# First version of a hand-synchronised, three-stage software pipeline over 32 samples: adapter with residual layer norm, then a per-sample linear layer with residual

A Trainium2 kernel in raw Bass, reviewed for correctness before it was run.

## The reference

~~~python
import numpy as np
import jax
import jax.numpy as jnp
def _softmax(x, axis=-1):
    return jax.nn.softmax(x, axis=axis)
def _gelu(x):
    return jax.nn.gelu(x, approximate=True)
def _silu(x):
    return jax.nn.silu(x)
def _sigmoid(x):
    return jax.nn.sigmoid(x)
def _layernorm(x, axis=-1, eps=1e-05):
    m = jnp.mean(x, axis=axis, keepdims=True)
    v = jnp.var(x, axis=axis, keepdims=True)
    return (x - m) / jnp.sqrt(v + eps)
def _scatter_add(tgt, idx, src, axis=0):
    return tgt.at[idx].add(src)
def _segment_sum(src, seg, n):
    return jax.ops.segment_sum(src, seg, n)
kernel_name = 'mk_cond_resid_d2_seqx_r2_25264b'
def setup_inputs(seed: int=0):
    np.random.seed(seed)
    _w = jnp.asarray
    def _rec_inputs():
        import jax
        import jax.numpy as jnp
        _rk = jax.random.key(seed)
        x = -7.109e-05 + 0.9999 * jax.random.normal(jax.random.fold_in(_rk, 1), (32, 512, 512), jnp.float32)
        _lenS = 512 - jax.random.randint(jax.random.fold_in(_rk, 7), (32,), 0, max(1, 512 // 4) + 1, jnp.int32)
        _lenS2 = 512 - jax.random.randint(jax.random.fold_in(_rk, 8), (32,), 0, max(1, 512 // 4) + 1, jnp.int32)
        itok_B_0_8 = jax.random.randint(jax.random.fold_in(_rk, 11), (32,), 0, 9, jnp.int32)
        itok_B_0_30 = jax.random.randint(jax.random.fold_in(_rk, 12), (32,), 0, 31, jnp.int32)
        return (x, itok_B_0_8, itok_B_0_30)
    x, itok_B_0_8, itok_B_0_30 = _rec_inputs()
    def _L0_cond_setup():
        import jax, jax.numpy as jnp
        import numpy as np
        LN_EPS = 1e-05
        key = jax.random.key(seed)
        ks = jax.random.split(key, 8)
        B, S, H, A, L = (32, 1024, 512, 128, 10)
        return {'hidden_states': jax.random.normal(ks[0], (B, S, H), dtype=jnp.float32), 'language_ids': jax.random.randint(ks[1], (B,), 0, L, dtype=jnp.int64), 'W1': jax.random.normal(ks[2], (L, H, A), dtype=jnp.float32) * (1.0 / np.sqrt(H)), 'b1': jnp.zeros((L, A), dtype=jnp.float32), 'W2': jax.random.normal(ks[3], (L, A, H), dtype=jnp.float32) * (1.0 / np.sqrt(A)), 'b2': jnp.zeros((L, H), dtype=jnp.float32), 'gamma': jnp.ones((L, H), dtype=jnp.float32), 'beta': jnp.zeros((L, H), dtype=jnp.float32)}
    _L0_cond_all = _L0_cond_setup()
    _L0_cond_in = {k: v for k, v in _L0_cond_all.items() if k in ('W1', 'b1', 'W2', 'b2', 'gamma', 'beta')}
    del _L0_cond_all
    def _L1_cond_setup():
        import jax, jax.numpy as jnp
        import numpy as np
        C, I, O = (32, 512, 512)
        B, T = (64, 256)
        key = jax.random.key(seed)
        kx, kc, kw, kb = jax.random.split(key, 4)
        x = jax.random.normal(kx, (B, T, I), dtype=jnp.float32)
        cat_ids = jax.random.randint(kc, (B,), 0, C)
        W = 0.02 * jax.random.normal(kw, (C, I, O), dtype=jnp.float32)
        b = jnp.zeros((C, O), dtype=jnp.float32)
        return {'x': x, 'cat_ids': cat_ids, 'W': W, 'b': b}
    _L1_cond_all = _L1_cond_setup()
    _L1_cond_in = {k: v for k, v in _L1_cond_all.items() if k in ('W', 'b')}
    del _L1_cond_all
    return {'x': x, 'itok_B_0_8': itok_B_0_8, 'itok_B_0_30': itok_B_0_30, 'L0_cond_W1': _L0_cond_in['W1'], 'L0_cond_b1': _L0_cond_in['b1'], 'L0_cond_W2': _L0_cond_in['W2'], 'L0_cond_b2': _L0_cond_in['b2'], 'L0_cond_gamma': _L0_cond_in['gamma'], 'L0_cond_beta': _L0_cond_in['beta'], 'L1_cond_W': _L1_cond_in['W'], 'L1_cond_b': _L1_cond_in['b']}
def reference(x, itok_B_0_8, itok_B_0_30, L0_cond_W1, L0_cond_b1, L0_cond_W2, L0_cond_b2, L0_cond_gamma, L0_cond_beta, L1_cond_W, L1_cond_b):
    import jax
    import jax.numpy as jnp
    def _L0_cond_ref(hidden_states, language_ids, W1, b1, W2, b2, gamma, beta):
        import jax, jax.numpy as jnp
        import numpy as np
        LN_EPS = 1e-05
        w1 = W1[language_ids]
        w2 = W2[language_ids]
        h = jnp.einsum('bsh,bha->bsa', hidden_states, w1) + b1[language_ids][:, None, :]
        h = jax.nn.relu(h)
        adapted = jnp.einsum('bsa,bah->bsh', h, w2) + b2[language_ids][:, None, :]
        x = hidden_states + adapted
        mean = jnp.mean(x, axis=-1, keepdims=True)
        var = jnp.mean(jnp.square(x - mean), axis=-1, keepdims=True)
        normed = (x - mean) * jax.lax.rsqrt(var + LN_EPS)
        return normed * gamma[language_ids][:, None, :] + beta[language_ids][:, None, :]
    def _L1_cond_ref(x, cat_ids, W, b):
        import jax, jax.numpy as jnp
        import numpy as np
        C, I, O = (32, 512, 512)
        B, T = (64, 256)
        selected_W = W[cat_ids]
        selected_b = b[cat_ids]
        if x.ndim == 2:
            return jnp.einsum('bi,bio->bo', x, selected_W) + selected_b
        return jnp.einsum('bti,bio->bto', x, selected_W) + selected_b[:, None, :]
    x = x + _L0_cond_ref(x, itok_B_0_8, L0_cond_W1, L0_cond_b1, L0_cond_W2, L0_cond_b2, L0_cond_gamma, L0_cond_beta)
    x = x + _L1_cond_ref(x, itok_B_0_30, L1_cond_W, L1_cond_b)
    return x
_drawn_inputs = setup_inputs
def setup_inputs(seed=0):
    import zlib
    import numpy as np
    out = dict(_drawn_inputs(seed))
    spreads = {'L0_cond_b1': (0.0, 0.1),
     'L0_cond_b2': (0.0, 0.1),
     'L0_cond_gamma': (1.0, 0.2),
     'L0_cond_beta': (0.0, 0.1),
     'L1_cond_b': (0.0, 0.1)}
    factors = {}
    for name, (base, spread) in spreads.items():
        noise = np.random.default_rng([zlib.crc32(name.encode()), seed]).standard_normal(out[name].shape)
        drawn = base * np.exp(spread * noise) if base else spread * noise
        out[name] = jnp.asarray(drawn.astype(out[name].dtype))
    for name, factor in factors.items():
        out[name] = (out[name] * factor).astype(out[name].dtype)
    return out
~~~

## The kernel

A first version; none has passed the check yet.

The kernel works on three samples at once: the adapter of sample k, the normalisation and transpose of sample k-1, and the conditional linear layer of sample k-2. Each of the five engines runs its own loop, and monotonic semaphores order them. Matrix products use float32r operands split into high and low parts, with three matmuls per product, to keep close to fp32 accuracy. The second residual is folded into the weights by adding an identity to the diagonal blocks of W, and gamma, beta and b1 come from a table transposed once at the start.

~~~python
import concourse.bass as bass
from concourse import mybir
from contextlib import ExitStack
class Step:
    def __init__(self, h, p):
        self.h, self.p = h, p
    def sample(self, back):
        return 2 * self.h + (self.p - back)
    def pairs(self, back):
        return self.h + (self.p - back) // 2
    def count(self, per, back, more):
        return (2 * per) * self.h + (per * (self.p - back) + more)
    def since(self, k):
        return 2 * self.h + self.p >= k if isinstance(self.h, int) else k <= 2
def adapter_then_conditional_linear(nc, x, lang_ids, cat_ids, W1, b1, W2, b2, gamma, beta, W, b, out):
    F32 = mybir.dt.float32
    F32R = mybir.dt.float32r
    I32 = mybir.dt.int32
    ALU = mybir.AluOpType
    ACT = mybir.ActivationFunctionType
    S, T, H = x.shape
    L, _, A = W1.shape
    G = W.shape[0]
    P = 128
    NT = T // P
    NC = H // P
    NP = 2 * NC + 1
    EPS = 1e-5
    assert A == P and NT == 4 and NC == 4 and S % 2 == 0
    x_rows = x.rearrange("s (p t) h -> s p t h", t=NT)
    out_rows = out.rearrange("s (p t) h -> s p t h", t=NT)
    w1_rows = W1.rearrange("l (c p) a -> l p c a", p=P)
    w_rows = W.rearrange("g (c p) o -> g p c o", p=P)
    ctx = ExitStack()
    with ctx:
        def sb(name, shape, dt=F32):
            return ctx.enter_context(nc.sbuf_tensor(name, shape, dt))
        def bank(name):
            return ctx.enter_context(nc.psum_tensor(name, [P, 512], F32))
        def sem(name):
            return ctx.enter_context(nc.semaphore(name))
        x_tok = [sb(f"x_tok{i}", [P, NT, H]) for i in range(2)]
        w1_raw = [sb(f"w1_raw{i}", [P, NC, A]) for i in range(2)]
        w2_raw = [sb(f"w2_raw{i}", [P, H]) for i in range(2)]
        w_raw = [sb(f"w_raw{i}", [P, NC, H]) for i in range(2)]
        b2_bc = [sb(f"b2_bc{i}", [P, H]) for i in range(2)]
        b_bc = [sb(f"b_bc{i}", [P, H]) for i in range(2)]
        params = [sb(f"params{i}", [P, NP]) for i in range(2)]
        xT_hi = sb("xT_hi", [P, NC, T], F32R)
        xT_lo = sb("xT_lo", [P, NC, T], F32R)
        xT_beta = [sb(f"xT_beta{i}", [P, NC, T]) for i in range(2)]
        w1_hi = sb("w1_hi", [P, NC, A], F32R)
        w1_lo = sb("w1_lo", [P, NC, A], F32R)
        w2_hi = sb("w2_hi", [P, H], F32R)
        w2_lo = sb("w2_lo", [P, H], F32R)
        hT_hi = sb("hT_hi", [P, T], F32R)
        hT_lo = sb("hT_lo", [P, T], F32R)
        y = sb("y", [P, NT, H])
        square = sb("square", [P, H])
        y_sum = sb("y_sum", [P, NT])
        neg_mean = sb("neg_mean", [P, NT])
        sq_sum = sb("sq_sum", [P, NT])
        std = sb("std", [P, NT])
        r0 = sb("r0", [P, NT])
        var_eps = sb("var_eps", [P, NT])
        newton = sb("newton", [P, NT])
        newton2 = sb("newton2", [P, NT])
        rstd = sb("rstd", [P, NT])
        neg_mean_rstd = sb("neg_mean_rstd", [P, NT])
        norm = sb("norm", [P, NT, H])
        x1T_hi = [sb(f"x1T_hi{i}", [P, NC, T], F32R) for i in range(2)]
        x1T_lo = [sb(f"x1T_lo{i}", [P, NC, T], F32R) for i in range(2)]
        w_hi = [sb(f"w_hi{i}", [P, NC, H], F32R) for i in range(2)]
        w_lo = [sb(f"w_lo{i}", [P, NC, H], F32R) for i in range(2)]
        out_half = [sb(f"out_half{i}", [P, NT // 2, H]) for i in range(2)]
        ident = sb("ident", [P, P])
        eps = sb("eps", [P, 1])
        ids = sb("ids", [1, 2, S], I32)
        param_rows = sb("param_rows", [L * NP, P])
        param_table = sb("param_table", [P, L, NP])
        x_bank = [bank(f"x_bank{i}") for i in range(2)]
        n_bank = [bank(f"n_bank{i}") for i in range(2)]
        d_bank = [bank(f"d_bank{i}") for i in range(2)]
        o_bank = [bank(f"o_bank{i}") for i in range(2)]
        setup_in = sem("setup_in")
        x_in = [sem(f"x_in{i}") for i in range(2)]
        adapter_in = [sem(f"adapter_in{i}") for i in range(2)]
        w_in = [sem(f"w_in{i}") for i in range(2)]
        b_in = [sem(f"b_in{i}") for i in range(2)]
        stored = [sem(f"stored{i}") for i in range(2)]
        table_turned = sem("table_turned")
        xT_done = sem("xT_done")
        up_done = sem("up_done")
        down_done = sem("down_done")
        nT_done = sem("nT_done")
        linear_done = sem("linear_done")
        w12_hi_done = sem("w12_hi_done")
        xT_copied = sem("xT_copied")
        norm_act_done = sem("norm_act_done")
        x1_hi_done = sem("x1_hi_done")
        w_hi_done = sem("w_hi_done")
        relu_done = sem("relu_done")
        h_hi_done = sem("h_hi_done")
        sq_done = sem("sq_done")
        std_done = sem("std_done")
        table_done = sem("table_done")
        xT_lo_done = sem("xT_lo_done")
        norm_dve_done = sem("norm_dve_done")
        x1_done = sem("x1_done")
        x1_lo_done = sem("x1_lo_done")
        h_lo_done = sem("h_lo_done")
        y_done = sem("y_done")
        mean_done = sem("mean_done")
        stat_done = sem("stat_done")
        rstd_only_done = sem("rstd_only_done")
        rstd_done = sem("rstd_done")
        out_done = sem("out_done")
        ident_done = sem("ident_done")
        w12_lo_done = sem("w12_lo_done")
        diag_done = sem("diag_done")
        x_b2_done = sem("x_b2_done")
        w_lo_done = sem("w_lo_done")
        OUT_CREDIT = 2
        STORE_CREDIT = 16
        block = ctx.enter_context(nc.Block())
        @block.sync
        def _(sp):
            sp.dma_start(ids[0:1, 0, :], lang_ids.rearrange("(o s) -> o s", o=1)).then_inc(setup_in, 16)
            sp.dma_start(ids[0:1, 1, :], cat_ids.rearrange("(o s) -> o s", o=1)).then_inc(setup_in, 16)
            def sample_id(which, s, count):
                return sp.value_load(ids[0:1, which, bass.ds(s, 1)], min_val=0, max_val=count - 1)
            def load_x(s, p):
                sp.dma_start(x_tok[p][:, :, :], x_rows[bass.ds(s, 1)].rearrange("o p t h -> p (o t) h")
                             ).then_inc(x_in[p], 16)
            def load_adapter(lang, p):
                sp.dma_start(w1_raw[p][:, :, :], w1_rows[bass.ds(lang, 1)].rearrange("o p c a -> p (o c) a")
                             ).then_inc(adapter_in[p], 16)
                sp.dma_start(w2_raw[p][:, :], W2[bass.ds(lang, 1)].rearrange("o a h -> (o a) h")
                             ).then_inc(adapter_in[p], 16)
                sp.dma_start(b2_bc[p][:, :], b2[bass.ds(lang, 1)].to_broadcast([P, H])
                             ).then_inc(adapter_in[p], 16)
            def load_params(lang, p):
                sp.dma_start(params[p][:, :], param_table[:, bass.ds(lang, 1), :].rearrange("p o n -> p (o n)")
                             ).then_inc(adapter_in[p], 16)
            def load_w(s, p):
                g = sample_id(1, s, G)
                sp.dma_start(w_raw[p][:, :, :], w_rows[bass.ds(g, 1)].rearrange("o p c h -> p (o c) h")
                             ).then_inc(w_in[p], 16)
            def load_b(s, p):
                g = sample_id(1, s, G)
                sp.dma_start(b_bc[p][:, :], b[bass.ds(g, 1)].to_broadcast([P, H])).then_inc(b_in[p], 16)
            def store(k, back, half):
                sp.wait_ge(out_done, k.count(NT, back, 2 * half + 2 + OUT_CREDIT))
                dst = out_rows[bass.ds(k.sample(back), 1)].rearrange("o p t h -> p (o t) h")
                sp.dma_start(dst[:, 2 * half:2 * half + 2, :], out_half[half][:, :, :]
                             ).then_inc(stored[half], 16)
            def step(h, p, loads=True, w_load=True, turn=True, linear=True):
                k, q = Step(h, p), 1 - p
                if loads:
                    lang = sample_id(0, k.sample(-1), L)
                    if k.since(1):
                        sp.wait_ge(y_done, k.count(NT, 0, 0))
                        sp.wait_ge(w12_lo_done, k.count(2, 0, 0))
                    load_x(k.sample(-1), q)
                    load_adapter(lang, q)
                if turn:
                    if k.since(2):
                        sp.wait_ge(out_done, k.count(NT, 2, OUT_CREDIT))
                    load_b(k.sample(1), q)
                if linear:
                    store(k, 2, 0)
                if loads:
                    if k.since(1):
                        sp.wait_ge(x1_done, k.count(NC, 0, 0))
                    load_params(lang, q)
                if w_load:
                    if k.since(2):
                        sp.wait_ge(w_lo_done, k.count(1, 1, 0))
                    load_w(k.sample(0), p)
                if linear:
                    store(k, 2, 1)
            sp.wait_ge(setup_in, 32)
            lang0 = sample_id(0, 0, L)
            load_x(0, 0)
            load_adapter(lang0, 0)
            for rows, at in ((gamma, 0), (beta, L * NC)):
                sp.dma_start(param_rows[at:at + L * NC, :], rows.rearrange("l (c p) -> (l c) p", p=P)
                             ).then_inc(setup_in, 16)
            sp.dma_start(param_rows[2 * L * NC:L * NP, :], b1).then_inc(setup_in, 16)
            sp.wait_ge(table_done, 3)
            load_params(lang0, 0)
            step(0, 0, turn=False, linear=False)
            step(0, 1, linear=False)
            with sp.Fori(1, S // 2 - 1) as h:
                step(h, 0)
                step(h, 1)
            step(S // 2 - 1, 0)
            step(S // 2 - 1, 1, loads=False)
            for p in range(2):
                step(S // 2, p, loads=False, w_load=False, turn=p == 0)
            for half in range(2):
                sp.wait_ge(stored[half], 16 * S + STORE_CREDIT)
        @block.gpsimd
        def _(pool):
            pool.memset(ident[:, :], 0.0).then_inc(ident_done, 1)
            pool.memset(eps[:, :], EPS).then_inc(ident_done, 1)
            pool.wait_ge(ident_done, 2)
            pool.affine_select(out=ident[:, :], in_=ident[:, :], compare_op=ALU.not_equal, fill=1.0,
                               base=0, pattern=[[-1, P]], channel_multiplier=1).then_inc(ident_done, 1)
            def step(h, p, adapter=True, turn=True):
                k, q = Step(h, p), 1 - p
                if adapter:
                    pool.wait_ge(w12_hi_done, k.count(2, 0, 1))
                    pool.tensor_tensor(w1_lo[:, :, :], w1_raw[p][:, :, :], w1_hi[:, :, :].bitcast(F32),
                                       ALU.subtract).then_inc(w12_lo_done, 1)
                    pool.wait_ge(w12_hi_done, k.count(2, 0, 2))
                    pool.tensor_tensor(w2_lo[:, :], w2_raw[p][:, :], w2_hi[:, :].bitcast(F32),
                                       ALU.subtract).then_inc(w12_lo_done, 1)
                if turn:
                    pool.wait_ge(w_in[q], 16 * k.pairs(1) + 16)
                    raw = w_raw[q][:, :, :]
                    blocks = bass.AP(raw.tensor, raw.offset, [[NC * H, P], [H + P, NC], [1, P]])
                    pool.tensor_tensor(blocks, blocks,
                                       ident[:, :].rearrange("p (o n) -> p o n", o=1).to_broadcast([P, NC, P]),
                                       ALU.add).then_inc(diag_done, 1)
                if adapter:
                    pool.wait_ge(xT_done, k.count(NC, 0, NC))
                    for t in range(NT):
                        pool.tensor_tensor(x_tok[p][:, t, :], x_tok[p][:, t, :], b2_bc[p][:, :],
                                           ALU.add).then_inc(x_b2_done, 1)
                if turn:
                    for c in range(NC):
                        pool.wait_ge(w_hi_done, k.count(NC, 1, c + 1))
                        ins = pool.tensor_tensor(w_lo[q][:, c, :], w_raw[q][:, c, :],
                                                 w_hi[q][:, c, :].bitcast(F32), ALU.subtract)
                    ins.then_inc(w_lo_done, 1)
            pool.wait_ge(ident_done, 3)
            step(0, 0, turn=False)
            step(0, 1)
            with pool.Fori(1, S // 2) as h:
                step(h, 0)
                step(h, 1)
            step(S // 2, 0, adapter=False)
        @block.scalar
        def _(act):
            def step(h, p, adapter=True, turn=True):
                k, q = Step(h, p), 1 - p
                first = not k.since(1)
                if adapter:
                    act.wait_ge(adapter_in[p], 64 * k.pairs(0) + 64)
                    if not first:
                        act.wait_ge(up_done, k.count(1, 0, 0))
                    act.activation(w1_hi[:, :, :], w1_raw[p][:, :, :], ACT.Copy).then_inc(w12_hi_done, 1)
                    if not first:
                        act.wait_ge(down_done, k.count(NT, 0, 0))
                    act.activation(w2_hi[:, :], w2_raw[p][:, :], ACT.Copy).then_inc(w12_hi_done, 1)
                def copy_xT(c):
                    act.wait_ge(xT_done, k.count(NC, 0, c + 1))
                    act.activation(xT_hi[:, c, :], x_bank[c % 2][:, :], ACT.Copy)
                    if c == 0 and k.since(2):
                        act.wait_ge(x1_done, k.count(NC, 1, 0))
                    act.activation(xT_beta[p][:, c, :], x_bank[c % 2][:, :], ACT.Identity,
                                   bias=params[p][:, NC + c:NC + c + 1]).then_inc(xT_copied, 1)
                def normalise(t):
                    act.activation(norm[:, t, :], y[:, t, :], ACT.Identity, scale=rstd[:, t:t + 1],
                                   bias=neg_mean_rstd[:, t:t + 1]).then_inc(norm_act_done, 1)
                def x1_hi(c):
                    act.wait_ge(x1_done, k.count(NC, 1, c + 1))
                    act.activation(x1T_hi[q][:, c, :], n_bank[c % 2][:, :], ACT.Copy).then_inc(x1_hi_done, 1)
                if adapter:
                    copy_xT(0)
                    copy_xT(1)
                if turn:
                    act.wait_ge(rstd_done, k.count(1, 0, 0))
                    if k.since(2):
                        act.wait_ge(nT_done, k.count(NC, 1, 0))
                    normalise(0)
                    normalise(1)
                if adapter:
                    copy_xT(2)
                    copy_xT(3)
                if turn:
                    x1_hi(0)
                    x1_hi(1)
                    act.wait_ge(diag_done, k.count(1, 0, 0))
                    for c in range(NC):
                        act.activation(w_hi[q][:, c, :], w_raw[q][:, c, :], ACT.Copy).then_inc(w_hi_done, 1)
                if adapter:
                    act.wait_ge(up_done, k.count(1, 0, 1))
                    act.activation(d_bank[0][:, :], d_bank[0][:, :], ACT.Relu,
                                   bias=params[p][:, 2 * NC:NP]).then_inc(relu_done, 1)
                    act.wait_ge(relu_done, k.count(1, 0, 1))
                    act.activation(hT_hi[:, :], d_bank[0][:, :], ACT.Copy).then_inc(h_hi_done, 1)
                if turn:
                    x1_hi(2)
                    x1_hi(3)
                if adapter:
                    for t in range(NT):
                        act.wait_ge(y_done, k.count(NT, 0, t + 1))
                        if t % 2 == 0:
                            act.wait_ge(mean_done, k.count(2, 0, t // 2 + 1))
                        act.activation(square[:, :], y[:, t, :], ACT.Square, bias=neg_mean[:, t:t + 1],
                                       accum_out=sq_sum[:, t:t + 1]).then_inc(sq_done, 1)
                    act.wait_ge(sq_done, k.count(NT, 0, NT))
                    act.activation(std[:, :], sq_sum[:, :], ACT.Sqrt, scale=1.0 / H,
                                   bias=eps[:, 0:1]).then_inc(std_done, 1)
            act.wait_ge(ident_done, 3)
            step(0, 0, turn=False)
            step(0, 1)
            with act.Fori(1, S // 2) as h:
                step(h, 0)
                step(h, 1)
            step(S // 2, 0, adapter=False)
        @block.vector
        def _(dve):
            STATS = 4
            dve.memset(r0[:, :], 0.0).then_inc(out_done, OUT_CREDIT)
            for half in range(2):
                dve.memset(newton[:, :], 0.0).then_inc(stored[half], STORE_CREDIT)
            dve.wait_ge(table_turned, 1)
            turned = n_bank[0]
            for at, n, lo in ((0, NC, 0), (L * NC, NC, NC), (2 * L * NC, 1, 2 * NC)):
                dve.tensor_copy(param_table[:, :, lo:lo + n],
                                turned[:, at:at + L * n].rearrange("p (l n) -> p l n", n=n)
                                ).then_inc(table_done, 1)
            def step(h, p, adapter=True, turn=True, linear=True):
                k, q = Step(h, p), 1 - p
                def xT_low(c):
                    dve.wait_ge(xT_copied, k.count(NC, 0, c + 1))
                    dve.tensor_tensor(xT_lo[:, c, :], x_bank[c % 2][:, :], xT_hi[:, c, :].bitcast(F32),
                                      ALU.subtract).then_inc(xT_lo_done, 1)
                def normalise(t):
                    dve.tensor_scalar(norm[:, t, :], y[:, t, :], rstd[:, t:t + 1], neg_mean_rstd[:, t:t + 1],
                                      ALU.mult, ALU.add).then_inc(norm_dve_done, 1)
                def output(t):
                    dve.wait_ge(linear_done, k.count(NT, 2, t + 1))
                    if t == 0:
                        dve.wait_ge(b_in[p], 16 * k.pairs(2) + 16)
                    if t % 2 == 0:
                        dve.wait_ge(stored[t // 2], k.count(16, 2, STORE_CREDIT))
                    dve.tensor_tensor(out_half[t // 2][:, t % 2, :], o_bank[t % 2][:, :], b_bc[p][:, :],
                                      ALU.add).then_inc(out_done, 1)
                def x1(c):
                    dve.wait_ge(nT_done, k.count(NC, 1, c + 1))
                    dve.scalar_tensor_tensor(n_bank[c % 2][:, :], n_bank[c % 2][:, :], params[q][:, c:c + 1],
                                             xT_beta[q][:, c, :], ALU.mult, ALU.add).then_inc(x1_done, 1)
                def x1_low(c):
                    dve.wait_ge(x1_hi_done, k.count(NC, 1, c + 1))
                    dve.tensor_tensor(x1T_lo[q][:, c, :], n_bank[c % 2][:, :], x1T_hi[q][:, c, :].bitcast(F32),
                                      ALU.subtract).then_inc(x1_lo_done, 1)
                def y_tile(t):
                    dve.wait_ge(down_done, k.count(NT, 0, t + 1))
                    dve.wait_ge(x_b2_done, k.count(NT, 0, t + 1))
                    dve.scalar_tensor_tensor(y[:, t, :], d_bank[(t + 1) % 2][:, :], 1.0, x_tok[p][:, t, :],
                                             ALU.mult, ALU.add, accum_out=y_sum[:, t:t + 1]
                                             ).then_inc(y_done, 1)
                def mean(i):
                    dve.wait_ge(y_done, k.count(NT, 0, 2 * i + 2))
                    dve.tensor_scalar(neg_mean[:, 2 * i:2 * i + 2], y_sum[:, 2 * i:2 * i + 2], -1.0 / H, None,
                                      ALU.mult).then_inc(mean_done, 1)
                if adapter:
                    xT_low(0)
                    xT_low(1)
                if turn:
                    normalise(2)
                    normalise(3)
                if linear:
                    output(0)
                if adapter:
                    xT_low(2)
                    xT_low(3)
                if turn:
                    x1(0)
                    x1(1)
                    x1_low(0)
                    x1_low(1)
                if linear:
                    output(1)
                if turn:
                    x1(2)
                if adapter:
                    dve.wait_ge(h_hi_done, k.count(1, 0, 1))
                    dve.tensor_tensor(hT_lo[:, :], d_bank[0][:, :], hT_hi[:, :].bitcast(F32),
                                      ALU.subtract).then_inc(h_lo_done, 1)
                if turn:
                    x1(3)
                    x1_low(2)
                    x1_low(3)
                if linear:
                    output(2)
                if adapter:
                    if k.since(1):
                        dve.wait_ge(norm_act_done, k.count(2, 0, 0))
                    y_tile(0)
                    y_tile(1)
                    mean(0)
                    y_tile(2)
                    y_tile(3)
                    mean(1)
                    dve.wait_ge(sq_done, k.count(NT, 0, NT))
                    dve.tensor_scalar(var_eps[:, :], sq_sum[:, :], 1.0 / H, EPS, ALU.mult, ALU.add
                                      ).then_inc(stat_done, 1)
                    dve.wait_ge(std_done, k.count(1, 0, 1))
                    dve.reciprocal(r0[:, :], std[:, :]).then_inc(stat_done, 1)
                    dve.wait_ge(stat_done, k.count(STATS, 0, 2))
                    dve.scalar_tensor_tensor(newton[:, :], r0[:, :], -0.5, var_eps[:, :], ALU.mult, ALU.mult
                                             ).then_inc(stat_done, 1)
                    dve.wait_ge(stat_done, k.count(STATS, 0, 3))
                    dve.tensor_tensor(newton2[:, :], newton[:, :], r0[:, :], ALU.mult).then_inc(stat_done, 1)
                    dve.wait_ge(stat_done, k.count(STATS, 0, 4))
                    dve.scalar_tensor_tensor(rstd[:, :], newton2[:, :], 1.5, r0[:, :], ALU.add, ALU.mult
                                             ).then_inc(rstd_only_done, 1)
                    dve.wait_ge(rstd_only_done, k.count(1, 0, 1))
                    dve.tensor_tensor(neg_mean_rstd[:, :], neg_mean[:, :], rstd[:, :], ALU.mult
                                      ).then_inc(rstd_done, 1)
                    dve.wait_ge(rstd_done, k.count(1, 0, 1))
                if linear:
                    output(3)
            step(0, 0, turn=False, linear=False)
            step(0, 1, linear=False)
            with dve.Fori(1, S // 2) as h:
                step(h, 0)
                step(h, 1)
            step(S // 2, 0, adapter=False)
            step(S // 2, 1, adapter=False, turn=False)
        @block.tensor
        def _(pe):
            def split_product(acc, lhs_hi, lhs_lo, rhs_hi, rhs_lo, first, last):
                pe.matmul(acc, lhs_hi, rhs_hi, start=first, stop=False)
                pe.matmul(acc, lhs_hi, rhs_lo, start=False, stop=False)
                return pe.matmul(acc, lhs_lo, rhs_hi, start=False, stop=last)
            def step(h, p, adapter=True, turn=True, linear=True):
                k, q = Step(h, p), 1 - p
                first = not k.since(1)
                def turn_x(c):
                    if c == 0:
                        pe.wait_ge(x_in[p], 16 * k.pairs(0) + 16)
                    if not first or c >= 2:
                        pe.wait_ge(xT_lo_done, k.count(NC, 0, c - 1))
                    for t in range(NT):
                        ins = pe.transpose(x_bank[c % 2][:, t * P:(t + 1) * P],
                                           x_tok[p][:, t, c * P:(c + 1) * P], ident[:, :])
                    ins.then_inc(xT_done, 1)
                def turn_norm(c):
                    if c == 0:
                        pe.wait_ge(norm_act_done, k.count(2, 0, 0))
                        pe.wait_ge(norm_dve_done, k.count(2, 0, 0))
                    if k.since(2) or c >= 2:
                        pe.wait_ge(x1_lo_done, k.count(NC, 1, c - 1))
                    for t in range(NT):
                        ins = pe.transpose(n_bank[c % 2][:, t * P:(t + 1) * P],
                                           norm[:, t, c * P:(c + 1) * P], ident[:, :])
                    ins.then_inc(nT_done, 1)
                def up():
                    pe.wait_ge(xT_lo_done, k.count(NC, 0, NC))
                    pe.wait_ge(w12_lo_done, k.count(2, 0, 1))
                    if not first:
                        pe.wait_ge(y_done, k.count(NT, 0, 0))
                    for c in range(NC):
                        ins = split_product(d_bank[0][:, :], w1_hi[:, c, :], w1_lo[:, c, :],
                                            xT_hi[:, c, :], xT_lo[:, c, :], c == 0, c == NC - 1)
                    ins.then_inc(up_done, 1)
                def down(t):
                    if t == 0:
                        pe.wait_ge(h_lo_done, k.count(1, 0, 1))
                        pe.wait_ge(w12_lo_done, k.count(2, 0, 2))
                    if t >= 2:
                        pe.wait_ge(y_done, k.count(NT, 0, t - 1))
                    tokens = slice(t * P, (t + 1) * P)
                    split_product(d_bank[(t + 1) % 2][:, :], hT_hi[:, tokens], hT_lo[:, tokens],
                                  w2_hi[:, :], w2_lo[:, :], True, True).then_inc(down_done, 1)
                def linear_tile(t):
                    if t == 0:
                        pe.wait_ge(x1_lo_done, k.count(NC, 2, NC))
                        pe.wait_ge(w_lo_done, k.count(1, 1, 0))
                    pe.wait_ge(out_done, k.count(NT, 2, t - 1 + OUT_CREDIT))
                    tokens = slice(t * P, (t + 1) * P)
                    for c in range(NC):
                        ins = split_product(o_bank[t % 2][:, :], x1T_hi[p][:, c, tokens], x1T_lo[p][:, c, tokens],
                                            w_hi[p][:, c, :], w_lo[p][:, c, :], c == 0, c == NC - 1)
                    ins.then_inc(linear_done, 1)
                if adapter:
                    turn_x(0)
                    turn_x(1)
                if linear:
                    linear_tile(0)
                if adapter:
                    turn_x(2)
                    turn_x(3)
                if turn:
                    turn_norm(0)
                    turn_norm(1)
                if linear:
                    linear_tile(1)
                if adapter:
                    up()
                if turn:
                    turn_norm(2)
                    turn_norm(3)
                if linear:
                    linear_tile(2)
                if adapter:
                    for t in range(NT):
                        down(t)
                if linear:
                    linear_tile(3)
            pe.wait_ge(ident_done, 3)
            pe.wait_ge(setup_in, 80)
            pe.transpose(n_bank[0][:, 0:L * NP], param_rows[:, :], ident[0:L * NP, 0:L * NP]
                         ).then_inc(table_turned, 1)
            pe.wait_ge(table_done, 3)
            step(0, 0, turn=False, linear=False)
            step(0, 1, linear=False)
            with pe.Fori(1, S // 2) as h:
                step(h, 0)
                step(h, 1)
            step(S // 2, 0, adapter=False)
            step(S // 2, 1, adapter=False, turn=False)
_INS = ["x", "itok_B_0_8", "itok_B_0_30", "L0_cond_W1", "L0_cond_b1", "L0_cond_W2", "L0_cond_b2",
        "L0_cond_gamma", "L0_cond_beta", "L1_cond_W", "L1_cond_b"]
def kernel(**inputs):
    import numpy as _np
    import concourse.bacc as _bacc
    from concourse import mybir as _mybir
    from concourse.bass_utils import run_bass_kernel_spmd as _run
    nc = _bacc.Bacc("TRN2", target_bir_lowering=False, num_devices=1)
    arrays, args = {}, []
    for name in _INS:
        a = _np.ascontiguousarray(inputs[name])
        arrays[f"in_{name}"] = a
        args.append(nc.dram_tensor(f"in_{name}", a.shape, _mybir.dt.from_np(a.dtype), kind="ExternalInput").ap())
    shape = inputs["x"].shape
    args.append(nc.dram_tensor("out", shape, _mybir.dt.float32, kind="ExternalOutput").ap())
    adapter_then_conditional_linear(nc, *args)
    r = _run(nc, [arrays], core_ids=[0])
    return r.results[0]["out"]
~~~

## The check

The check is the build for the chip, then a run in the instruction-level simulator with its race detector on. The run must end, and the outputs must be finite and agree with the reference within bounds. The ways it can end:

A. it passes
B. a data race: two accesses to the same memory (SBUF, PSUM or DRAM) that nothing orders, a PSUM bank conflict among them
C. a semaphore race: a wait that different increments can meet, or an increment or clear that is not ordered with a wait and can change what the wait sees
D. deadlock or hang: instructions wait on each other for ever, whether the build finds the cycle, the simulator stops, or the run times out
E. NaN or inf turns up in an output or on the way
F. wrong values: finite, but they differ from the reference by more than the check allows
G. a read of memory that was never written or still holds another tile's data, or an access out of bounds
H. the build refuses the kernel: no space, an operand or instruction that the hardware rules do not allow, or a check of the builder such as low-precision accumulation
I. the chip stops the program with an error

## The review, before the run

Step k is `2*h + p`, and the waits scale as `per*(k-back)+more`. The steps before, inside and after each loop were traced for k = 0, 1, 2, 31, 32 and 33.

**Loads.**
- `load_x` and `load_adapter` for sample k+1 overwrite the buffers of sample k-1. SP first waits for `y_done >= 4k` and `w12_lo_done >= 2k`. These cover the PE transposes, the Pool b2 add, the ACT high copies and the Pool low parts.
- `params[q]` is reloaded only after `x1_done >= 4k`, its last read.
- ACT waits for all four DMAs at `64 * k.pairs(0) + 64`, so a partial count cannot release it.
- `b_bc[q]` is reloaded after `out_done >= 4(k-2)+2`, which is every output through sample k-3.
- `w_raw[p]` is reloaded after `w_lo_done >= k-1`.

**PSUM, eight banks.**
- `x_bank`: PE writes, ACT reads twice, then DVE reads after `xT_copied`. PE returns at `xT_lo_done >= 4k+c-1`.
- `n_bank`: the order is PE, DVE `x1`, ACT `x1_hi`, DVE `x1_low`, then PE through `x1_lo_done`. The start-up table use ends at `table_done` 3.
- `d_bank[0]`: `up`, relu, `hT_hi` and `hT_lo` run in sequence, then `down(1)` follows `h_lo_done`. `down(2)` and `down(3)` wait for y tiles 0 and 1, and the next `up` waits for `y_done >= 4k`.
- `o_bank`: at k=2 the thresholds are 1, 2, 3, 4 against a credit of 2, so tile 2 waits for output 0. At k=3 tile 0 waits for 5, which is output 2. No bank is shared by two engines at once.

**Single-buffered SBUF.**
- `xT_hi`, `xT_lo` and `w1_*` are guarded by ACT's `up_done >= k`. `w2_*` and `hT_*` are guarded by `down_done >= 4k`.
- `y` and `rstd` are guarded by `norm_act_done >= 2k` and `sq_done`.
- `norm` is guarded by `nT_done >= 4(k-1)` on ACT and by the earlier `x1(3)` on DVE.
- `x1T_*` and `w_*` are rewritten only after `turn_norm` of step k, which PE issues after `linear_tile(3)` of step k-1.
- Same-engine dependences have waits: `relu_done`, `sq_done`, `stat_done` (2, 3, 4 of 4), `rstd_only_done` and `rstd_done`.

**Deadlock.** Following each engine's order within a step gives no cycle. `output(0)` needs `linear_tile(0)`, which precedes `turn_x(2)`. `turn_norm(2)` needs `x1_low(0)`, which precedes `output(1)`. In the tail, `w_in[1]` reaches 256, `x1_lo_done` 128, `w_lo_done` 32, `out_done` 130 and each `stored` 528, which match the final waits.

**Semaphores.** `stored[half]` gets 16 from a DVE memset and then DMA increments. The memset precedes the output whose `out_done` lets SP issue the first store, so the order is fixed. Only DVE raises `out_done`. The Trainium skill, "DMA: Bandwidth & Descriptors", advises a dedicated DMA semaphore that starts at zero. This credit departs from that advice, but every threshold stays a multiple of 16.

**Layouts.** Tokens are `p*4+t` on both load and store. The parameter table has 40+40+10 = 90 rows. The diagonal pattern `[H + P, NC]` ends at element 2047 of a 2048-element row, so it stays in its row. The row index `c*128+p` matches `w_rows`.

**Numerics.** Dropping lo·lo is harmless. The variance is centred, and the Newton step `(1.5 - 0.5·r0²·v)·r0` is correct. All float32r operands are written as float32r.

**Space.** SBUF use is about 185 KiB per partition, under the roughly 208 KiB that the Trainium skill, "SBUF — State Buffer", gives as usable. PSUM is exactly full.

**Least trusted place.** The credits `then_inc(out_done, OUT_CREDIT)` and `then_inc(stored[half], STORE_CREDIT)` are compute increments larger than 1. Close behind are builder forms that reading cannot confirm: `accum_out` on `scalar_tensor_tensor`, the size-one merge in `"o p t h -> p (o t) h"`, and the hand-built `bass.AP`. A refusal of the first two would come at build time.

Chances: A 0.67, B 0.06, C 0.05, D 0.03, E 0.02, F 0.05, G 0.02, H 0.09, I 0.01.

Forecast: A

## The result

The version failed with a data race.

~~~text
RaceCondition: Single-core race (core 0)
WRITE(newton) without proper synchronization with prior op WRITE(newton) which is DVE instruction #2, but this WRITE is only synchronized with DVE instructions through #0.
Prior Instruction I-913 : DVE Memset out=[dt.float32@newton_set:[[4, 128], [1, 4]]] mode=Const constant=0  update:S[stored0]+=16
Current Instruction I-914 : DVE Memset out=[dt.float32@newton_set:[[4, 128], [1, 4]]] mode=Const constant=0  update:S[stored1]+=16
~~~

## The repair

A later version passed the same check. Against the failing version:

~~~diff
--- before.py
+++ after.py
@@ -56,7 +56,6 @@
         hT_hi = sb("hT_hi", [P, T], F32R)
         hT_lo = sb("hT_lo", [P, T], F32R)
         y = sb("y", [P, NT, H])
-        square = sb("square", [P, H])
         y_sum = sb("y_sum", [P, NT])
         neg_mean = sb("neg_mean", [P, NT])
         sq_sum = sb("sq_sum", [P, NT])
@@ -75,6 +74,7 @@
         out_half = [sb(f"out_half{i}", [P, NT // 2, H]) for i in range(2)]
         ident = sb("ident", [P, P])
         eps = sb("eps", [P, 1])
+        spare = sb("spare", [P, 3])
         ids = sb("ids", [1, 2, S], I32)
         param_rows = sb("param_rows", [L * NP, P])
         param_table = sb("param_table", [P, L, NP])
@@ -142,12 +142,10 @@
             def load_params(lang, p):
                 sp.dma_start(params[p][:, :], param_table[:, bass.ds(lang, 1), :].rearrange("p o n -> p (o n)")
                              ).then_inc(adapter_in[p], 16)
-            def load_w(s, p):
-                g = sample_id(1, s, G)
+            def load_w(g, p):
                 sp.dma_start(w_raw[p][:, :, :], w_rows[bass.ds(g, 1)].rearrange("o p c h -> p (o c) h")
                              ).then_inc(w_in[p], 16)
-            def load_b(s, p):
-                g = sample_id(1, s, G)
+            def load_b(g, p):
                 sp.dma_start(b_bc[p][:, :], b[bass.ds(g, 1)].to_broadcast([P, H])).then_inc(b_in[p], 16)
             def store(k, back, half):
                 sp.wait_ge(out_done, k.count(NT, back, 2 * half + 2 + OUT_CREDIT))
@@ -156,17 +154,20 @@
                              ).then_inc(stored[half], 16)
             def step(h, p, loads=True, w_load=True, turn=True, linear=True):
                 k, q = Step(h, p), 1 - p
+                if w_load:
+                    cat_w = sample_id(1, k.sample(0), G)
+                if turn:
+                    cat_b = sample_id(1, k.sample(1), G)
                 if loads:
                     lang = sample_id(0, k.sample(-1), L)
                     if k.since(1):
                         sp.wait_ge(y_done, k.count(NT, 0, 0))
-                        sp.wait_ge(w12_lo_done, k.count(2, 0, 0))
                     load_x(k.sample(-1), q)
                     load_adapter(lang, q)
                 if turn:
                     if k.since(2):
                         sp.wait_ge(out_done, k.count(NT, 2, OUT_CREDIT))
-                    load_b(k.sample(1), q)
+                    load_b(cat_b, q)
                 if linear:
                     store(k, 2, 0)
                 if loads:
@@ -176,7 +177,7 @@
                 if w_load:
                     if k.since(2):
                         sp.wait_ge(w_lo_done, k.count(1, 1, 0))
-                    load_w(k.sample(0), p)
+                    load_w(cat_w, p)
                 if linear:
                     store(k, 2, 1)
             sp.wait_ge(setup_in, 32)
@@ -299,7 +300,7 @@
                         act.wait_ge(y_done, k.count(NT, 0, t + 1))
                         if t % 2 == 0:
                             act.wait_ge(mean_done, k.count(2, 0, t // 2 + 1))
-                        act.activation(square[:, :], y[:, t, :], ACT.Square, bias=neg_mean[:, t:t + 1],
+                        act.activation(norm[:, t, :], y[:, t, :], ACT.Square, bias=neg_mean[:, t:t + 1],
                                        accum_out=sq_sum[:, t:t + 1]).then_inc(sq_done, 1)
                     act.wait_ge(sq_done, k.count(NT, 0, NT))
                     act.activation(std[:, :], sq_sum[:, :], ACT.Sqrt, scale=1.0 / H,
@@ -314,9 +315,9 @@
         @block.vector
         def _(dve):
             STATS = 4
-            dve.memset(r0[:, :], 0.0).then_inc(out_done, OUT_CREDIT)
+            dve.memset(spare[:, 0:1], 0.0).then_inc(out_done, OUT_CREDIT)
             for half in range(2):
-                dve.memset(newton[:, :], 0.0).then_inc(stored[half], STORE_CREDIT)
+                dve.memset(spare[:, 1 + half:2 + half], 0.0).then_inc(stored[half], STORE_CREDIT)
             dve.wait_ge(table_turned, 1)
             turned = n_bank[0]
             for at, n, lo in ((0, NC, 0), (L * NC, NC, NC), (2 * L * NC, 1, 2 * NC)):
~~~

## Which parts matter

Each of these was run through the same check:

- only the part of the repair at lines 78 to 150 (from `ids = sb("ids", [1, 2, S], I32)`) of the failing version: failed with a data race, as before
- only the part of the repair at lines 159 to 159 (from `if loads:`) of the failing version: failed with a data race, as before
- the repair without its part at lines 59 to 59 (from `square = sb("square", [P, H])`) of the failing version: passed the check
- the repair without its part at lines 163 to 169 (from `sp.wait_ge(w12_lo_done, k.count(2, 0, 0))`) of the failing version: gave wrong values ("output 0 (32, 512, 512): relative error 6.589e-02 (under 2e-2 is asked for); farthest at (22, 292, 148): -5.031361103057861 for -5.637053489685059")
- the repair without its part at lines 179 to 179 (from `load_w(k.sample(0), p)`) of the failing version: gave wrong values ("output 0 (32, 512, 512): relative error 5.822e-01 (under 2e-2 is asked for); farthest at (28, 63, 412): -2.6799368858337402 for 4.152960777282715")

## Why

The fault is in the start-up lines of the vector block:

`for half in range(2):`
`dve.memset(newton[:, :], 0.0).then_inc(stored[half], STORE_CREDIT)`

The loop is unrolled. Its first trip writes all of `newton` and raises `stored[0]`. Its second trip writes the same bytes and raises `stored[1]`. The tool names these two instructions as I-913 and I-914, with `S[stored0]+=16` and `S[stored1]+=16`.

The vector engine executes no wait between them. Its first wait, `dve.wait_ge(table_turned, 1)`, comes after both. The checker does not take the first memset as finished when the second starts merely because the vector engine issues them in order. The first `newton` memset is DVE instruction #2, and the second is "only synchronized with DVE instructions through #0". That leaves a write after a write on the same bytes with nothing between them. The zeros do not matter: the memsets exist only to carry credit increments, and `newton` served as a scratch destination.

The lines of the repair that remove this are `spare = sb("spare", [P, 3])` and the loop's changed memset destination. `spare[:, 1 + half:2 + half]` gives the loop columns 1 and 2, and the `out_done` credit takes column 0. No two memsets share a byte, so the conflicting pair no longer exists. This removes the conflict itself, and no check is suppressed. The credits themselves, `OUT_CREDIT` and `STORE_CREDIT`, are unchanged in the passing version, so they were not at fault.

The move of the `out_done` credit from `r0` to `spare[:, 0:1]` does not concern the reported pair, because `r0` and `newton` are different buffers.

The part runs agree. The part at lines 78 to 150 declares `spare` but leaves the memsets on `newton`, and it failed as before. The part at line 159 only loads the category ids earlier on SP, and it also failed as before.

Two partial repairs gave wrong values, but for another reason. The repair changes `load_w` and `load_b` to take a category. With the part at lines 163 to 169 left out, `load_b(k.sample(1), q)` passes a sample number where a category is expected, so the wrong row of `b` is loaded. With the part at line 179 left out, `load_w(k.sample(0), p)` does the same to `W`. Sample numbers 0 to 31 are valid categories, so nothing goes out of bounds. These runs show mismatched halves of a refactoring. Neither reported a race, so the parts left out were not needed to remove it.

Removing `sp.wait_ge(w12_lo_done, k.count(2, 0, 0))` is unrelated. `y_done >= 4k` already implies that wait, because PE's `down(0)` waits for both low parts before any y tile can be computed.

One further change has the same pattern. In the failing version ACT writes `square[:, :]` four times per step. The waits between those writes are `y_done` and `mean_done`, which depend on DVE and not on the previous Square. `sq_done` is awaited only after the fourth. The repair sends each tile to its own `norm[:, t, :]`. `norm` is free by then, because `x1_hi(3)` waits on `x1_done`, which follows `nT_done`. The run that kept line 59 kept only the unused declaration, and it passed, so it does not test those writes.

The evidence does not settle whether `square` would have been the next report. Neither the memset change alone with `spare`, nor the memset change without the `norm[:, t, :]` change, was tried (not run).

## On a chip

For the reported pair, nothing shown points to harm on a chip. Both writes store 0.0, and by the code nothing reads `newton` before the Newton step writes it again, so either order leaves the same result. The Trainium skill, "VectorE: DVE Perf Modes", reports stale data when one Vector instruction reads what the one before it wrote with no semaphore between them. It reports no measurement of two writes in a row, so what the same pattern with differing data would leave is not shown.

## The review in hindsight

The step that went wrong is "Same-engine dependences have waits: `relu_done`, `sq_done`, `stat_done` (2, 3, 4 of 4), `rstd_only_done` and `rstd_done`." That list covers reads after writes. It assumes without checking that no engine writes the same bytes twice in a row.

The review then named the credit lines as its least trusted place, but it looked only at what they increment: "compute increments larger than 1". It followed `stored` to 528 and the memset's order against the first store, both correctly. It did not ask where the memset writes. Reading the destination of `dve.memset(newton[:, :], 0.0)` together with `for half in range(2)` shows two writes to one buffer with no `wait_ge` between them.

`square` is missing from the review's list of single-buffered SBUF as well. Four ACT instructions per step write it before the `sq_done` wait, which is the same pattern.

The other traces fit what the runs show. The repair keeps the credits and every wait except the implied `w12_lo_done`, and it passes. Since forms such as `accum_out` and the hand-built `bass.AP` stay in that passing version, the doubt about a build refusal is also closed.

## What to carry to other kernels

In hand-synchronised code, check writes after writes on a single engine as well as reads after writes: this check refuses two vector-engine writes in a row to the same bytes with no wait between them, even when both store the same constant. The accumulating matmuls of this kernel, which write one bank in a row with no wait, pass it. Look first at destinations nobody reads, such as memsets that only carry a semaphore credit, and give each its own bytes. When a repair changes a helper's parameter from an index to a looked-up value, change every caller too; a leftover index that is still in range gives wrong values with no error.
